# A change to a kernel

A Trainium2 kernel in raw Bass. Each change is traced through the code before it is run; then its result is given, and at the end why.

## The inputs

From the reference program:

~~~python
kernel_name = 'mk_gnn_resnorm_d2_gnn_r16_2f83c0'
~~~

The reference program's inputs, by name, type and shape:

~~~text
x: float32 [2500, 128]
src: int32 [82500]
dst: int32 [82500]
edge_attr_100: float32 [82500, 100]
edge_weight: float32 [82500]
L0_gnn_mlp_w1: float32 [6, 100, 128]
L0_gnn_mlp_b1: float32 [6, 128]
L0_gnn_mlp_w2: float32 [6, 128, 128]
L0_gnn_mlp_b2: float32 [6, 128]
L0_gnn_conv_w1: float32 [6, 128, 128]
L0_gnn_conv_w2: float32 [6, 128, 128]
L0_gnn_conv_b2: float32 [6, 128]
L0_gnn_lin_w: float32 [6, 128, 128]
L0_gnn_lin_b: float32 [6, 128]
L1_gnn_W1: float32 [3, 128, 128]
L1_gnn_b1: float32 [3, 128]
L1_gnn_W2: float32 [3, 128, 128]
L1_gnn_b2: float32 [3, 128]
L1_gnn_eps: float32 [3]
~~~

## The kernel

This version passes the check below. Parts that the changes do not touch are left out, as marked.

~~~python
import concourse.bass as bass
from concourse import mybir
from contextlib import ExitStack
import math
P = 128
N = 2500
E = 82500
F = 128
G = 100
L0 = 6
L1 = 3
TPG = 4
GE = TPG * P
S = 6
U = 18
Q = U // S
NG = -(-E // GE)
NIT = NG // U
assert NG % U == 0 and U % S == 0
EP = NG * GE
WIN = 32
KMAX = N // WIN + 1
CH = 512
NCH = -(-N // CH)
NP = NCH * CH
START_MAX = N
NCOL = N + WIN
NB = NP // P
# ... lines 29 to 34 stand in the diff
CUTOFF = 10.0
LN2 = math.log(2.0)
XCLAMP = 40.0
LN_EPS = 1e-5
EW_W1, EW_W2, EW_B1, EW_N = 0, F, 2 * F, 2 * F + 1
# ... lines 40 to 50 stand in the diff
        def psum(name, n):
            return [ctx.enter_context(nc.psum_tensor(f"{name}{i}", [P, 512], f32)) for i in range(n)]
        def sem(name):
            return ctx.enter_context(nc.semaphore(name))
        def slot_sems(name, n=S):
            return [sem(f"{name}{i}") for i in range(n)]
        hT = sb("hT", [P, NP])
        aggT = sb("aggT", [P, NP])
        ident = sb("ident", [P, P])
# ... lines 60 to 68 stand in the diff
        b2_rest = sb("b2_rest", [1, 2, F])
        b2_flat = sb("b2_flat", [1, 3, F], bf16)
        b2_parts = sb("b2_parts", [3, GE], bf16)
        node_w = sb("node_w", [P, NW_N])
        cb2_ln2 = sb("cb2_ln2", [P, 1])
# ... lines 74 to 77 left out
        base_f = sb("base_f", [P, NG])
        base_i = sb("base_i", [P, NG], i32)
        span_max = sb("span_max", [P, 1])
        span_i = sb("span_i", [P, 1], i32)
        span_s = sb("span_s", [P, 1], i32)
        passes = sb("passes", [P, 1], i32)
        counts = sb("counts", [P, NB + 1, NCOL], bf16)
        src_f = sb("src_f", [P, NG * TPG])
        scratch = counts[:, :, :].rearrange("p b n -> p (b n)").bitcast(f32)
# ... lines 87 to 92 stand in the diff
        ones_mat = sb("ones_mat", [P, P], bf16)
        rel_count = sb("rel_count", [P, BT])
# ... lines 95 to 98 left out
        attr = attr_buf[0:G]
        xT = attr_buf[:, 0:NCH, :].rearrange("p c n -> p (c n)")
        idx = sb("idx", [P, S, TPG], i32)
        rows = sb("rows", [P, S, GE])
        stage = rows[:, 0:NCH, :]
        rel_now = sb("rel_now", [P, U * TPG])
        cut_now = sb("cut_now", [P, U * TPG])
        win_now = sb("win_now", [P, WIN])
# ... lines 107 to 112 stand in the diff
        onehot = sb("onehot", [P, 2, HB * TPG, WIN])
        msg_flat = msg[:, :, :].rearrange("p b n -> p (b n)").bitcast(bf16)
        hi, mid, lo = parts = [src_hot[:, 0, :], src_hot[:, 1, :], msg_flat[:, 0:NP]]
        ps_h, ps_w, ps_a = (psum(name, 2) for name in ("ps_h", "ps_w", "ps_a"))
# ... lines 117 to 130 stand in the diff
                                                            ("mm2_", "msg_", "hot_", "agg_", "add_"))
        equal_done = slot_sems("equal_")
        exp_done = slot_sems("exp_")
        slices_set, win_set, count_slices = sem("slices_set"), sem("win_set"), sem("count_slices")
        tile_hot, tile_counted = slot_sems("tile_hot", TPG), slot_sems("tile_counted", TPG)
        count_added = sem("count_added")
        counts_ready = sem("counts_ready")
        hi_done, mid_done, lo_done, agg_sum, agg_in = (sem(s) for s in
            ("hi_done", "mid_done", "lo_done", "agg_sum", "agg_in"))
# ... lines 140 to 152 stand in the diff
        class Uses:
            def __init__(self, eng, n):
                self.eng, self.n, self.regs = eng, n, {}
            def value(self, u, scale=1, prime=1):
# ... lines 157 to 160 left out
            def wait(self, sems, u):
                self.eng.wait_ge(sems[u % S], self.value(u))
            def wait_count(self, sem, j):
                self.eng.wait_ge(sem, self.value(j * S))
            def wait_dma(self, sems, u, dmas=1):
                self.eng.wait_ge(sems[u % S], self.value(u, 16 * dmas, 0))
        def reached(c):
# ... lines 168 to 173 stand in the diff
        block = ctx.enter_context(nc.Block())
        @block.sync
        def _(sp):
# ... lines 177 to 184 stand in the diff
                    with sp.Fori(0, NIT) as it:
                        uses = Uses(sp, layer * (K * NIT) + k * NIT + it)
                        for u in range(U):
                            g = it * U + u
                            uses.wait(msg_done, u - S)
                            sp.dma_start(idx[:, u % S, :], src_d[bass.ds(g, 1)].rearrange("a p t -> (a p) t")
                                         ).then_inc(idx_in[u % S], 16)
                            if with_attr:
                                uses.wait(mm1_done, u - S)
# ... lines 194 to 215 stand in the diff
                sp.wait_ge(gin_w_free, g + 1)
                sp.dma_start(gin_w[:, :], gin_w_d[bass.ds(g, 1)].rearrange("a p t -> (a p) t")
                             ).then_inc(gin_w_in, 16)
                with sp.If(most > COUNT_MAX):
                    edge_loads(L0 + g, False)
# ... lines 221 to 239 stand in the diff
                        for u in range(U):
                            uses.wait_dma(idx_in, u)
                            uses.wait(msg_done, u - S)
# ... lines 243 to 257 stand in the diff
                pe.sem_inc(s, 1)
            def project(c, m, copied):
                pe.wait_ge(proj_copied, copied)
                for j in range(CH // P):
                    mm = pe.matmul(ps_t[c % 2][:, j * P:(j + 1) * P], hT[:, c * CH + j * P:c * CH + (j + 1) * P],
                                   m, start=True, stop=True)
                mm.then_inc(proj_done, 1)
# ... lines 265 to 269 left out
            K = load_passes(pe)
            def aggregate(uses, u, source):
                uses.wait(hot_done, u - u % HB)
                uses.wait(add_done, u - 2)
                for t in range(TPG):
                    mm = pe.matmul(ps_a[u % 2][:, 0:WIN], source[:, t * F:(t + 1) * F], onehot[:, u // HB % 2, u % HB * TPG + t, :],
                                   start=(t == 0), stop=(t == TPG - 1))
                mm.then_inc(agg_done[u % S], 1)
            def count_tile(uses, q):
# ... lines 279 to 282 left out
                for b in range(NB + 1):
                    src_side = src_hot[:, q % 2, b * P:(b + 1) * P] if b < NB else ones_mat[:, :]
                    mm = pe.matmul(ps_c[:, b * WIN:(b + 1) * WIN], src_side, dst_hot[:, j % 2, t, :],
# ... lines 286 to 295 stand in the diff
                                pe.wait_ge(b2_in, layer * (16 * TPG) + 16 * TPG)
                            if i < U:
                                uses.wait_dma(attr_in, i)
                                uses.wait(ssp_done, i - 2)
                                pe.matmul(ps_h[i % 2][:, :], edge_w[0:G, EW_W1:EW_W1 + F], attr[:, i % S, :],
                                          start=True, stop=True).then_inc(mm1_done[i % S], 1)
                            u = i - 2
                            if 0 <= u < U:
# ... lines 304 to 306 left out
                                for t in range(TPG):
                                    mm = pe.matmul(ps_w[u % 2][:, t * F:(t + 1) * F], hid[:, u % 3, t * P:(t + 1) * P],
                                                   edge_w[:, EW_W2:EW_W2 + F], start=False, stop=(t == TPG - 1))
                                mm.then_inc(mm2_done[u % S], 1)
                            u = i - 4
                            if u >= 0:
                                uses.wait(msg_done, u)
# ... lines 314 to 338 stand in the diff
                        pe.wait_ge(ln_sum, r * NCH + c + 1)
                        if c >= 2:
                            pe.wait_ge(ln_dev, r * NCH + c - 1)
                        pe.matmul(ps_h[c % 2][:, :], mean_mat[:, :], col(hT, c), start=True, stop=True
# ... lines 343 to 353 left out
            with pe.Fori(0, L1) as g:
# ... lines 355 to 365 left out
                with pe.Else():
                    for c in range(NCH):
                        for r, done in enumerate((hi_done, mid_done, lo_done)):
                            for b in range(NB):
# ... lines 370 to 376 left out
                                mm = pe.matmul(ps_t[c % 2][:, 0:reached(c)], parts[r][:, b * P:(b + 1) * P],
# ... lines 378 to 380 left out
                for c in range(NCH + 1):
# ... lines 382 to 387 left out
                    if c >= 1:
                        d = c - 1
                        pe.wait_ge(n_act, (g + L0) * NCH + d + 1)
                        if d >= 2:
                            pe.wait_ge(h_done, (g + L0) * NCH + d - 1)
                        pe.matmul(ps_w[d % 2][:, :], gin_w[:, GW_W2:GW_W2 + F], hid[:, d % 2, :],
                                  start=True, stop=True).then_inc(n_prod2, 1)
            layer_norm(1)
            for c in range(NCH):
                pe.wait_ge(ln_done, NCH + c + 1)
                project(c, ident[:, :], (L0 + L1 + 1) * NCH + c + 1)
# ... lines 399 to 442 stand in the diff
                        act.wait_ge(ln_dev, r * NCH + c + 1)
                        if c >= 2:
                            act.wait_ge(ln_var, r * NCH + c - 1)
                        act.activation(lg[:, c % 2, :], col(hT, c), ACT.Square).then_inc(ln_sq, 1)
                    if c >= 1:
# ... lines 448 to 451 left out
                        act.activation(ex[:, d % 2, :], ps_w[d % 2][:, :], ACT.Sqrt, bias=eps_col[:, :]
                                       ).then_inc(ln_std, 1)
            layer_norm(0)
            most = load_most_edges(act)
# ... lines 456 to 462 stand in the diff
                        if c < NCH:
                            act.wait_ge(proj_done, (g + (L0 + 1)) * NCH + c + 1)
                            act.copy(col(hi, c), ps_t[c % 2]).then_inc(hi_done, 1)
                        if c >= 1:
                            act.wait_ge(proj_copied, (g + (L0 + 1)) * NCH + c + 2)
                            act.copy(col(mid, c - 1), stage[:, c - 1, :]).then_inc(mid_done, 1)
                    act.wait_ge(agg_clear, g + (L0 + 1))
# ... lines 470 to 474 left out
                for c in range(NCH):
# ... lines 476 to 478 left out
                    act.activation(hid[:, c % 2, :], ps_h[c % 2][:, :], ACT.Relu,
                                   bias=gin_w[:, GW_B1:GW_B1 + 1]).then_inc(n_act, 1)
            layer_norm(1)
            for c in range(NCH):
                done = (L0 + L1 + 1) * NCH + c
# ... lines 484 to 487 left out
                act.dma_start(out_d[c * CH:c * CH + full * P, :].rearrange("(j p) f -> p j f", p=P),
                              stage[:, c, 0:full * F].rearrange("p (j f) -> p j f", f=F)).then_inc(out_done, 16)
# ... lines 490 to 493 left out
            act.wait_ge(out_done, 16 * (NCH + (1 if N % P else 0)))
        @block.vector
# ... lines 496 to 503 stand in the diff
            dve.wait_ge(pre, 1)
            grouped = dst_f[:, :].rearrange("p (g t) -> p g t", t=TPG)
            dve.tensor_reduce(base_f[:, :], grouped, AX.X, ALU.min)
# ... lines 507 to 512 stand in the diff
            dve.tensor_copy(src_f[:, :], src_i).then_inc(pre, 1)
            dve.wait_ge(ends_reduced, 1)
            dve.tensor_scalar(base_f[:, :], ends_all[:, 0, :], -1.0, None, ALU.mult).then_inc(pre, 1)
            dve.tensor_tensor(span, ends_all[:, 0, :], ends_all[:, 1, :], ALU.add).then_inc(pre, 1)
            dve.wait_ge(pre, 8)
            dve.tensor_reduce(span_max[:, :], span, AX.X, ALU.max).then_inc(pre, 1)
            dve.wait_ge(pre, 9)
            dve.tensor_copy(span_i[:, :], span_max[:, :]).then_inc(pre, 1)
            dve.wait_ge(pre, 10)
            dve.tensor_scalar(span_s[:, :], span_i[:, :], WIN.bit_length() - 1, None, ALU.arith_shift_right
                              ).then_inc(pre, 1)
            dve.wait_ge(pre, 11)
# ... lines 525 to 542 stand in the diff
                        t[:, first:first + tiles].unsqueeze(2).broadcast_to([P, tiles, WIN]))
            def match(u, signal):
                win, dst = windows_of(rel_now, u * TPG, HB * TPG)
                dve.tensor_tensor(onehot[:, u // HB % 2, :, :], win, dst, ALU.is_equal).then_inc(signal[u % S], 1)
# ... lines 547 to 566 left out
            def count_hot(uses, q):
                before = q - 2
                uses.wait_count(tile_counted[before % TPG], before // TPG)
                if q % TPG == 0:
                    win, dst = windows_of(rel_count, q, TPG)
# ... lines 572 to 574 left out
            def add_counts(uses, j, b):
# ... lines 576 to 579 left out
                dve.tensor_tensor(window, window, ps_c.rearrange("p (b w) -> p b w", w=WIN), ALU.add
                                  ).then_inc(count_added, 1)
            def iteration_slices(it, n):
# ... lines 583 to 589 stand in the diff
                    rest = b2_row[:, :] if r == 0 else b2_rest[:, r - 1, :]
                    dve.tensor_copy(b2_flat[:, r, :], rest).then_inc(b2_split, 1)
                    if r < 2:
# ... lines 593 to 600 stand in the diff
                        n = dve.snap(layer * (K * NIT) + k * NIT + it)
                        dve.wait_ge(win_set, (layer * K + k) * 2 + 2)
                        uses = Uses(dve, n)
# ... lines 604 to 609 stand in the diff
                                dve.tensor_scalar(xc[:, i % 2, :], ps_h[i % 2][:, :], edge_w[:, EW_B1:EW_B1 + 1],
                                                  XCLAMP, ALU.add, ALU.min).then_inc(clamp_done[i % S], 1)
                            u = i - 1
                            if 0 <= u < U:
                                uses.wait(log_done, u)
# ... lines 615 to 620 left out
                            if 0 <= u < U:
# ... lines 622 to 625 left out
                                dve.tensor_tensor(msg[:, u % 3, :], ps_w[u % 2][:, :], rows[:, u % S, :], ALU.mult
                                                  ).then_inc(msg_done[u % S], 1)
                                if u % HB == 0:
                                    weigh(uses, u)
                            if i in COUNT_STEP:
# ... lines 631 to 659 stand in the diff
                for c in range(NCH + 2):
                    if c < NCH:
# ... lines 662 to 664 left out
                    if c >= 2:
                        d = c - 2
                        dve.wait_ge(ln_std, r * NCH + d + 1)
                        dve.reciprocal(ex[:, d % 2, :], ex[:, d % 2, :]).then_inc(ln_inv, 1)
                        dve.wait_ge(ln_inv, r * NCH + d + 1)
                        dve.tensor_tensor(col(hT, d), col(hT, d), ex[:, d % 2, :], ALU.mult).then_inc(ln_done, 1)
                        if keep:
                            dve.wait_ge(ln_done, r * NCH + d + 1)
                            dve.tensor_copy(col(xT, d), col(hT, d)).then_inc(ln_keep, 1)
# ... lines 674 to 683 stand in the diff
            most = load_most_edges(dve)
            with dve.Fori(0, L1) as g:
                dve.wait_ge(gin_w_in, g * 16 + 16)
                dve.tensor_scalar(eps1[:, :], gin_w[:, GW_EPS:GW_EPS + 1], 1.0, None, ALU.add).then_inc(eps1_set, 1)
# ... lines 688 to 730 left out
def kernel(x, src, dst, edge_attr_100, edge_weight, L0_gnn_mlp_w1, L0_gnn_mlp_b1, L0_gnn_mlp_w2, L0_gnn_mlp_b2,
# ... lines 732 to 742 left out
    xT = np.ascontiguousarray(padded(arr(x), NP).T)
    src_g = np.ascontiguousarray(padded(arr(src), EP).reshape(NG, TPG, P).transpose(0, 2, 1))
    src_c = by_column(padded(arr(src), EP))
# ... lines 746 to 759 stand in the diff
    ident = np.eye(P, dtype=np.float32)
# ... lines 761 to 767 stand in the diff
        args.append(nc.dram_tensor(f"in_{name}", a.shape, mybir.dt.from_np(a.dtype), kind="ExternalInput").ap())
    out = nc.dram_tensor("out", (N, F), mybir.dt.float32, kind="ExternalOutput").ap()
    gnn_program(nc, *args, out)
    return run_bass_kernel_spmd(nc, [arrays], core_ids=[0]).results[0]["out"]
~~~

## The check

Each version is built for the chip and then run in the instruction-level simulator with its race detector on. The run must end, and the outputs must be finite and agree with the reference within bounds. A version can fail by a data race, a semaphore race, a deadlock, NaN or inf, wrong values, a read of memory that it has not written, or a refusal by the build. The simulator fills memory that was never written with NaN and refuses most reads of bytes that still belong to an earlier tile.

## Change 1, to the kernel above

~~~diff
--- before.py
+++ after.py
@@ -29,6 +29,8 @@
 HB = 2
 BG = NG // (L0 * NIT)
 BT = BG * TPG
+EARLY_AT = [(c + 1) * CH * NIT // N + 1 for c in range(NCH - 1)]
+assert len(set(EARLY_AT)) == NCH - 1 and EARLY_AT[-1] < NIT
 assert S % HB == 0 and U % HB == 0
 assert BG * L0 * NIT == NG and BG == Q
 COUNT_MAX = 255
@@ -40,11 +42,11 @@
 NW_CW2, NW_LIN, NW_NEXT, NW_CB2, NW_LB, NW_N = 0, F, 2 * F, 3 * F, 3 * F + 1, 3 * F + 2
 GW_W1, GW_W2, GW_B1, GW_B2, GW_EPS, GW_N = 0, F, 2 * F, 2 * F + 1, 2 * F + 2, 2 * F + 3
 COUNT_STEP = {1 + q + 2 * (q // TPG): q for q in range(BT)}
-def gnn_program(nc, xT_d, src_d, srcc_d, dst_d, ew_d, attr_d, edge_w_d, b2_d, first_w_d, node_w_d, gin_w_d, ident_d, iota_d, out_d):
+def gnn_program(nc, xT_d, src_d, srcc_d, dst_d, plan_d, ew_d, attr_d, edge_w_d, b2_d, first_w_d, node_w_d, gin_w_d, ident_d, iota_d, out_d):
     f32, i32, bf16, i16 = mybir.dt.float32, mybir.dt.int32, mybir.dt.bfloat16, mybir.dt.int16
     ACT, ALU, AX = mybir.ActivationFunctionType, mybir.AluOpType, mybir.AxisListType
     RMAX = bass.bass_isa.ReduceOp.max
-    table_d = nc.dram_tensor("node_table", [NP, F], f32, kind="Internal").ap()
+    table_d = [nc.dram_tensor(f"node_table{i}", [NP, F], f32, kind="Internal").ap() for i in range(2)]
     with ExitStack() as ctx:
         def sb(name, shape, dt=f32):
             return ctx.enter_context(nc.sbuf_tensor(name, shape, dt))
@@ -60,9 +62,13 @@
         mean_mat = sb("mean_mat", [P, P])
         ones3 = sb("ones3", [3, P], bf16)
         iota = sb("iota", [P, NP], i16)
-        half = sb("half", [P, 1])
+        half_col = sb("half_col", [P, 1])
         half_pi = sb("half_pi", [P, 1])
         eps_col = sb("eps_col", [P, 1])
+        plan = sb("plan", [P, NG + NIT])
+        early_now = sb("early_now", [P, NIT], i32)
+        slack = sb("slack", [P, 1])
+        sorted_dst = sb("sorted_dst", [P, 1])
         edge_w = sb("edge_w", [P, EW_N])
         b1_ln2 = sb("b1_ln2", [P, 1])
         b2_row = sb("b2_row", [1, F])
@@ -87,6 +93,10 @@
         dst_i, src_i, len_raw, len_mask = (scratch[:, i * NG * TPG:(i + 1) * NG * TPG] for i in range(4))
         dst_i, src_i = dst_i.bitcast(i32), src_i.bitcast(i32)
         ends, ends_all, span = (scratch[:, (4 * TPG + 2 * i) * NG:(4 * TPG + min(2 * i + 2, 5)) * NG] for i in range(3))
+        TABLES, ALL = (4 * TPG + 5) * NG, (NB + 1) * NCOL // 2
+        CLEAR_ACT = TABLES + 2 * NP
+        CLEAR_DVE = CLEAR_ACT + 5000
+        CLEAR_POOL = CLEAR_DVE + 4800
         ends, ends_all = (t.rearrange("p (a g) -> p a g", a=2) for t in (ends, ends_all))
         src_hot = sb("src_hot", [P, 2, NP], bf16)
         dst_hot = sb("dst_hot", [P, 2, TPG, WIN], bf16)
@@ -107,6 +117,7 @@
         xc = sb("xc", [P, 2, GE])
         first_w = xc[:, 1, 0:F]
         ex = sb("ex", [P, 2, GE])
+        stage_one = ex[:, 0, :]
         lg = sb("lg", [P, 2, GE])
         hid = sb("hid", [P, 3, GE])
         msg = sb("msg", [P, 3, GE])
@@ -117,14 +128,17 @@
         ps_pair = ctx.enter_context(nc.psum_tensor("ps_pair", [P, 1024], f32))
         ps_t = [ps_pair[:, 0:512], ps_pair[:, 512:1024]]
         ps_c = ps_pair[:, 0:(NB + 1) * WIN]
-        dst_in, first_in, consts_in, consts_set = sem("dst_in"), sem("first_in"), sem("consts_in"), sem("consts_set")
+        dst_in, first_in, plan_in, consts_in, consts_set = (sem(s) for s in
+            ("dst_in", "first_in", "plan_in", "consts_in", "consts_set"))
         pre = sem("pre")
         ends_reduced, cosine_done, ready = sem("ends_reduced"), sem("cosine_done"), sem("ready")
         edge_w_in, node_w_in, gin_w_in = sem("edge_w_in"), sem("node_w_in"), sem("gin_w_in")
         b2_split, b2_in = sem("b2_split"), sem("b2_in")
-        node_w_free, gin_w_free = sem("node_w_free"), sem("gin_w_free")
+        gin_w_free = sem("gin_w_free")
         b1_set, cb2_set, eps1_set = sem("b1_set"), sem("cb2_set"), sem("eps1_set")
-        table_in = slot_sems("table_in", NCH)
+        table_in = sem("table_in")
+        early_set, act_cleared, pool_cleared, dve_cleared = (sem(s) for s in
+            ("early_set", "act_cleared", "pool_cleared", "dve_cleared"))
         attr_in, idx_in, rows_in = slot_sems("attr_in"), slot_sems("idx_in"), slot_sems("rows_in")
         mm1_done, clamp_done, log_done, ssp_done = (slot_sems(s) for s in ("mm1_", "clamp_", "log_", "ssp_"))
         mm2_done, msg_done, hot_done, agg_done, add_done = (slot_sems(s) for s in
@@ -140,13 +154,13 @@
         proj_done, proj_copied = sem("proj_done"), sem("proj_copied")
         n_prod1, n_clamp, n_exp, n_act, n_ssp, n_prod2 = (sem(s) for s in
             ("n_prod1", "n_clamp", "n_exp", "n_act", "n_ssp", "n_prod2"))
-        x_in = sem("x_in")
+        x_in, h_kept = sem("x_in"), sem("h_kept")
         h_done, agg_clear, z_done = sem("h_done"), sem("agg_clear"), sem("z_done")
         ln_sum, ln_mean, ln_dev, ln_sq, ln_var, ln_std, ln_inv, ln_done, ln_keep = (sem(s) for s in
             ("ln_sum", "ln_mean", "ln_dev", "ln_sq", "ln_var", "ln_std", "ln_inv", "ln_done", "ln_keep"))
         out_done = sem("out_done")
         gate = sem("gate")
-        table_rows = table_d.rearrange("(c j p) f -> c p j f", j=CH // P, p=P)
+        table_rows = [t.rearrange("(c j p) f -> c p j f", j=CH // P, p=P) for t in table_d]
         def load_passes(eng):
             eng.wait_ge(ready, 1)
             return eng.value_load(passes[0:1, 0:1], min_val=1, max_val=KMAX)
@@ -168,6 +182,8 @@
             return min(CH, NCOL - c * CH)
         def col(t, c):
             return t[:, c * CH:(c + 1) * CH]
+        def load_early(eng, it, least=0):
+            return eng.value_load(early_now[0:1, bass.ds(it, 1)], min_val=least, max_val=NCH - 1)
         def load_most_edges(eng):
             eng.wait_ge(counts_ready, 1)
             return eng.value_load(most_edges_i[0:1, 0:1], min_val=0, max_val=COUNT_MAX + 1)
@@ -177,8 +193,19 @@
             sp.dma_start(dst_i, dst_d).then_inc(dst_in, 16)
             sp.dma_start(first_w, first_w_d).then_inc(first_in, 16)
             sp.dma_start(hT[:, :], xT_d).then_inc(first_in, 16)
+            sp.dma_start(plan[:, :], plan_d).then_inc(plan_in, 16)
             for t, s in ((len_raw, ew_d), (src_i, srcc_d), (ident, ident_d), (iota, iota_d)):
                 sp.dma_start(t[:, :], s).then_inc(consts_in, 16)
+            def edge_weights(layer):
+                sp.dma_start(edge_w[:, :], edge_w_d[bass.ds(layer, 1)].rearrange("a p t -> (a p) t")
+                             ).then_inc(edge_w_in, 16)
+                sp.dma_start(b2_row[:, :], b2_d[bass.ds(layer, 1)].rearrange("a p t -> (a p) t")
+                             ).then_inc(edge_w_in, 16)
+                sp.wait_ge(b2_split, layer * 5 + 5)
+                for t in range(TPG):
+                    sp.dma_start(b2_parts[:, t * F:(t + 1) * F], b2_flat[0:1, :, :]).then_inc(b2_in, 16)
+            sp.dma_start(node_w[:, :], node_w_d[0]).then_inc(node_w_in, 16)
+            edge_weights(0)
             K = load_passes(sp)
             def edge_loads(layer, with_attr):
                 with sp.Fori(0, K) as k:
@@ -194,22 +221,12 @@
                                 sp.dma_start(attr[:, u % S, :], attr_d[bass.ds(g, 1)].rearrange("a p t -> (a p) t")
                                              ).then_inc(attr_in[u % S], 16)
             with sp.Fori(0, L0) as layer:
-                sp.wait_ge(add_done[(U - 1) % S], layer * (K * (NIT * Q)) + 1)
-                sp.dma_start(edge_w[:, :], edge_w_d[bass.ds(layer, 1)].rearrange("a p t -> (a p) t")
-                             ).then_inc(edge_w_in, 16)
-                sp.dma_start(b2_row[:, :], b2_d[bass.ds(layer, 1)].rearrange("a p t -> (a p) t")
-                             ).then_inc(edge_w_in, 16)
-                sp.wait_ge(b2_split, layer * 5 + 5)
-                for t in range(TPG):
-                    sp.dma_start(b2_parts[:, t * F:(t + 1) * F], b2_flat[0:1, :, :]).then_inc(b2_in, 16)
-                sp.wait_ge(node_w_free, layer + 1)
-                sp.wait_ge(proj_done, layer * NCH + NCH)
-                sp.dma_start(node_w[:, :], node_w_d[bass.ds(layer, 1)].rearrange("a p t -> (a p) t")
-                             ).then_inc(node_w_in, 16)
                 edge_loads(layer, True)
+                sp.wait_ge(add_done[(U - 1) % S], (layer + 1) * (K * (NIT * Q)) + 1)
+                edge_weights(layer + 1)
             sp.wait_ge(add_done[(U - 1) % S], L0 * (K * (NIT * Q)) + 1)
             sp.dma_start(xT, xT_d).then_inc(x_in, 16)
-            sp.wait_ge(node_w_free, L0 + 1)
+            sp.wait_ge(node_w_in, 16 * (L0 + 1))
             sp.wait_ge(proj_done, (L0 + 1) * NCH)
             most = load_most_edges(sp)
             with sp.Fori(0, L1) as g:
@@ -221,19 +238,20 @@
         @block.gpsimd
         def _(pool):
             pool.memset(half_pi[:, :], math.pi / 2).then_inc(consts_set, 1)
-            pool.memset(half[:, :], 0.5).then_inc(consts_set, 1)
+            pool.memset(half_col[:, :], 0.5).then_inc(consts_set, 1)
             pool.memset(ones3[:, :], 1.0).then_inc(consts_set, 1)
             pool.memset(ones_mat[:, :], 1.0).then_inc(consts_set, 1)
             pool.memset(mean_mat[:, :], 1.0 / F).then_inc(consts_set, 1)
             pool.memset(eps_col[:, :], LN_EPS).then_inc(consts_set, 1)
+            pool.memset(scratch[:, CLEAR_DVE:CLEAR_POOL], 0.0).then_inc(pool_cleared, 1)
             pool.wait_ge(pre, 3)
             pool.partition_all_reduce(ends_all[:, :, :].rearrange("p a g -> p (a g)"),
                                       ends[:, :, :].rearrange("p a g -> p (a g)"), P, RMAX).then_inc(ends_reduced, 1)
+            pool.memset(scratch[:, CLEAR_POOL:ALL], 0.0).then_inc(pool_cleared, 1)
             K = load_passes(pool)
-            def gather(layer, tables):
-                for c in range(NCH):
-                    pool.wait_ge(table_in[c], tables * 16)
-                    pool.sem_inc(gate, 1)
+            def gather(layer, tables, half):
+                pool.wait_ge(table_in, tables * (16 * NCH))
+                pool.sem_inc(gate, 1)
                 with pool.Fori(0, K) as k:
                     with pool.Fori(0, NIT) as it:
                         uses = Uses(pool, layer * (K * NIT) + k * NIT + it)
@@ -243,15 +261,17 @@
                             pool.sem_inc(gate, 1)
                             for t in range(TPG):
                                 pool.indirect_dma_start(
-                                    out=rows[:, u % S, t * F:(t + 1) * F], out_offset=None, in_=table_d[:, :],
+                                    out=rows[:, u % S, t * F:(t + 1) * F], out_offset=None, in_=table_d[half][:, :],
                                     in_offset=bass.IndirectOffsetOnAxis(ap=idx[:, u % S, t:t + 1], axis=0),
                                 ).then_inc(rows_in[u % S], 16)
-            with pool.Fori(0, L0) as layer:
-                gather(layer, layer + 1)
+            with pool.Fori(0, L0 // 2) as pair:
+                for half in range(2):
+                    layer = pool.snap(pair * 2 + half)
+                    gather(layer, layer + 1, half)
             most = load_most_edges(pool)
             with pool.If(most > COUNT_MAX):
                 with pool.Fori(L0, L0 + L1) as layer:
-                    gather(layer, layer + 2)
+                    gather(layer, layer + 2, 0)
         @block.tensor
         def _(pe):
             for s in mm1_done + mm2_done + agg_done + tile_counted:
@@ -286,10 +306,29 @@
                                    start=(t == 0 and b % (512 // WIN) == 0), stop=(t == TPG - 1),
                                    skip_group_check=True)
                 mm.then_inc(tile_counted[t], 1)
+            def node_chunk(start, done):
+                pe.matmul(ps_h[0][:, :], node_w[:, NW_CW2:NW_CW2 + F], aggT[:, bass.ds(start, CH)],
+                          start=True, stop=True).then_inc(n_prod1, 1)
+                pe.wait_ge(n_ssp, done)
+                pe.matmul(ps_w[0][:, :], node_w[:, NW_LIN:NW_LIN + F], hid[:, 0, :], start=True, stop=True
+                          ).then_inc(n_prod2, 1)
+                pe.wait_ge(h_done, done)
+                pe.wait_ge(proj_copied, done + (NCH + 1))
+                for j in range(CH // P):
+                    mm = pe.matmul(ps_t[0][:, j * P:(j + 1) * P], hid[:, 1, j * P:(j + 1) * P],
+                                   node_w[:, NW_NEXT:NW_NEXT + F], start=True, stop=True)
+                mm.then_inc(proj_done, 1)
+            pe.wait_ge(early_set, 1)
             with pe.Fori(0, L0) as layer:
                 with pe.Fori(0, K) as k:
                     with pe.Fori(0, NIT) as it:
                         uses = Uses(pe, layer * (K * NIT) + k * NIT + it)
+                        with pe.If(load_early(pe, it) > 0):
+                            early = load_early(pe, it, 1)
+                            start = pe.snap(early * CH - CH)
+                            pe.wait_ge(node_w_in, layer * 16 + 16)
+                            uses.wait(add_done, -1)
+                            node_chunk(start, layer * NCH + early)
                         for i in range(U + 4):
                             if i == 0:
                                 pe.wait_ge(edge_w_in, layer * 32 + 32)
@@ -314,25 +353,30 @@
                                 aggregate(uses, u, msg[:, u % 3, :])
                             if i - 1 in COUNT_STEP:
                                 count_tile(uses, COUNT_STEP[i - 1])
-                pe.wait_ge(node_w_in, layer * 16 + 16)
-                pe.wait_ge(add_done[(U - 1) % S], (layer + 1) * (K * (NIT * Q)) + 1)
-                for c in range(NCH + 2):
-                    if c < NCH:
-                        if c >= 2:
-                            pe.wait_ge(n_ssp, layer * NCH + c - 1)
-                        pe.matmul(ps_h[c % 2][:, :], node_w[:, NW_CW2:NW_CW2 + F], col(aggT, c),
-                                  start=True, stop=True).then_inc(n_prod1, 1)
-                    d = c - 1
-                    if 0 <= d < NCH:
-                        pe.wait_ge(n_ssp, layer * NCH + d + 1)
-                        if d >= 2:
-                            pe.wait_ge(h_done, layer * NCH + d - 1)
-                        pe.matmul(ps_w[d % 2][:, :], node_w[:, NW_LIN:NW_LIN + F], hid[:, d % 2, :],
-                                  start=True, stop=True).then_inc(n_prod2, 1)
-                    d = c - 2
-                    if d >= 0:
-                        pe.wait_ge(h_done, layer * NCH + d + 1)
-                        project(d, node_w[:, NW_NEXT:NW_NEXT + F], layer * NCH + NCH + d + 1)
+                with pe.If(load_early(pe, NIT - 1) > 0):
+                    pe.wait_ge(node_w_in, layer * 16 + 16)
+                    pe.wait_ge(add_done[(U - 1) % S], (layer + 1) * (K * (NIT * Q)) + 1)
+                    node_chunk((NCH - 1) * CH, layer * NCH + NCH)
+                with pe.Else():
+                    pe.wait_ge(node_w_in, layer * 16 + 16)
+                    pe.wait_ge(add_done[(U - 1) % S], (layer + 1) * (K * (NIT * Q)) + 1)
+                    for c in range(NCH + 2):
+                        if c < NCH:
+                            if c >= 2:
+                                pe.wait_ge(n_ssp, layer * NCH + c - 1)
+                            pe.matmul(ps_h[c % 2][:, :], node_w[:, NW_CW2:NW_CW2 + F], col(aggT, c),
+                                      start=True, stop=True).then_inc(n_prod1, 1)
+                        d = c - 1
+                        if 0 <= d < NCH:
+                            pe.wait_ge(n_ssp, layer * NCH + d + 1)
+                            if d >= 2:
+                                pe.wait_ge(h_done, layer * NCH + d - 1)
+                            pe.matmul(ps_w[d % 2][:, :], node_w[:, NW_LIN:NW_LIN + F], hid[:, d % 2, :],
+                                      start=True, stop=True).then_inc(n_prod2, 1)
+                        d = c - 2
+                        if d >= 0:
+                            pe.wait_ge(h_done, layer * NCH + d + 1)
+                            project(d, node_w[:, NW_NEXT:NW_NEXT + F], layer * NCH + NCH + d + 1)
             def layer_norm(r):
                 for c in range(NCH + 1):
                     if c < NCH:
@@ -399,44 +443,76 @@
         @block.scalar
         def _(act):
             act.preload_act_table_set("natural_log_exp_and_others")
+            act.wait_ge(agg_clear, 1)
+            act.copy(scratch[:, TABLES:TABLES + NP], aggT[:, :]).then_inc(act_cleared, 1)
+            act.copy(scratch[:, TABLES + NP:CLEAR_ACT], aggT[:, :]).then_inc(act_cleared, 1)
             act.sem_inc(proj_copied, 2)
             for s in exp_done + log_done:
                 act.sem_inc(s, 1)
-            def project(table, c):
+            def store(rows_of_chunk, c, copies, half):
+                def to(table):
+                    act.wait_ge(proj_copied, copies + 2)
+                    act.dma_start(table_rows[table][bass.ds(c, 1)].rearrange("c p j f -> (c p) j f"),
+                                  rows_of_chunk.rearrange("p (j f) -> p j f", f=F)).then_inc(table_in, 16)
+                if isinstance(half, int):
+                    to(half)
+                else:
+                    with act.If(half > 0):
+                        to(1)
+                    with act.Else():
+                        to(0)
+            def project(table, c, half):
                 act.wait_ge(proj_done, table * NCH + c + 1)
                 act.copy(stage[:, c, :], ps_t[c % 2]).then_inc(proj_copied, 1)
-                act.wait_ge(proj_copied, table * NCH + c + 3)
-                act.dma_start(table_rows[c], stage[:, c, :].rearrange("p (j f) -> p j f", f=F)
-                              ).then_inc(table_in[c], 16)
+                store(stage[:, c, :], c, table * NCH + c + 1, half)
             for c in range(NCH):
-                project(0, c)
+                project(0, c, 0)
             act.wait_ge(consts_set, 6)
             act.wait_ge(pre, 4)
             act.activation(cut[:, :], cut[:, :], ACT.Sin, bias=half_pi[:, :], scale=-math.pi / CUTOFF
                            ).then_inc(cosine_done, 1)
             act.preload_act_table_set("natural_log_exp_and_others")
             K = load_passes(act)
+            def node_chunk(c, done, half):
+                act.wait_ge(n_clamp, done)
+                act.activation(xc[:, 0, :], xc[:, 0, :], ACT.Exp).then_inc(n_exp, 1)
+                act.wait_ge(n_exp, done)
+                act.activation(lg[:, 0, :], xc[:, 0, :], ACT.Ln, bias=half_col[:, :], scale=0.5).then_inc(n_act, 1)
+                act.wait_ge(proj_done, done + NCH)
+                act.wait_ge(table_in, (done + (NCH - 1)) * 16)
+                act.copy(stage_one, ps_t[0]).then_inc(proj_copied, 1)
+                store(stage_one, c, done + NCH, half)
+            act.wait_ge(early_set, 1)
             with act.Fori(0, L0) as layer:
+                next_half = act.snap((layer + 1) & 1)
                 with act.Fori(0, K) as k:
                     with act.Fori(0, NIT) as it:
                         uses = Uses(act, layer * (K * NIT) + k * NIT + it)
+                        with act.If(load_early(act, it) > 0):
+                            early = load_early(act, it, 1)
+                            node_chunk(act.snap(early - 1), layer * NCH + early, next_half)
                         for u in range(U):
                             uses.wait(clamp_done, u)
-                            act.activation(ex[:, u % 2, :], xc[:, u % 2, :], ACT.Exp).then_inc(exp_done[u % S], 1)
+                            act.activation(xc[:, u % 2, :], xc[:, u % 2, :], ACT.Exp).then_inc(exp_done[u % S], 1)
                             uses.wait(exp_done, u)
-                            act.activation(lg[:, u % 2, :], ex[:, u % 2, :], ACT.Ln, bias=half[:, :], scale=0.5
+                            act.activation(lg[:, u % 2, :], xc[:, u % 2, :], ACT.Ln, bias=half_col[:, :], scale=0.5
                                            ).then_inc(log_done[u % S], 1)
-                for c in range(NCH + 2):
-                    if c < NCH:
-                        act.wait_ge(n_clamp, layer * NCH + c + 1)
-                        act.activation(ex[:, c % 2, :], xc[:, c % 2, :], ACT.Exp).then_inc(n_exp, 1)
-                        act.wait_ge(n_exp, layer * NCH + c + 1)
-                        act.activation(lg[:, c % 2, :], ex[:, c % 2, :], ACT.Ln, bias=half[:, :], scale=0.5
-                                       ).then_inc(n_act, 1)
-                    if c >= 2:
-                        project(layer + 1, c - 2)
-            for c in range(NCH):
-                act.wait_ge(table_in[c], 16 * (L0 + 1))
+                with act.If(load_early(act, NIT - 1) > 0):
+                    node_chunk(NCH - 1, layer * NCH + NCH, next_half)
+                with act.Else():
+                    for c in range(NCH + 2):
+                        if c < NCH:
+                            act.wait_ge(n_clamp, layer * NCH + c + 1)
+                            act.activation(xc[:, c % 2, :], xc[:, c % 2, :], ACT.Exp).then_inc(n_exp, 1)
+                            act.wait_ge(n_exp, layer * NCH + c + 1)
+                            act.activation(lg[:, c % 2, :], xc[:, c % 2, :], ACT.Ln, bias=half_col[:, :], scale=0.5
+                                           ).then_inc(n_act, 1)
+                        if c >= 2:
+                            project(layer + 1, c - 2, next_half)
+                act.wait_ge(proj_done, layer * NCH + 2 * NCH)
+                act.dma_start(node_w[:, :], node_w_d[bass.ds(layer + 1, 1)].rearrange("a p t -> (a p) t")
+                              ).then_inc(node_w_in, 16)
+            act.wait_ge(table_in, (L0 + 1) * NCH * 16)
             def layer_norm(r):
                 for c in range(NCH + 1):
                     if c < NCH:
@@ -456,7 +532,7 @@
             with act.Fori(0, L1) as g:
                 with act.If(most > COUNT_MAX):
                     for c in range(NCH):
-                        project(g + (L0 + 1), c)
+                        project(g + (L0 + 1), c, 0)
                     act.sem_inc(agg_in, NCH)
                 with act.Else():
                     for c in range(NCH + 1):
@@ -496,8 +572,9 @@
         def _(dve):
             for s in clamp_done + ssp_done + msg_done + equal_done + hot_done + add_done + tile_hot + [count_added]:
                 dve.sem_inc(s, 1)
-            dve.sem_inc(node_w_free, 1)
             dve.sem_inc(gin_w_free, 1)
+            dve.sem_inc(h_kept, 1)
+            dve.memset(aggT[:, :], 0.0).then_inc(agg_clear, 1)
             dve.wait_ge(dst_in, 16)
             dst_f = rel
             dve.tensor_copy(dst_f[:, :], dst_i).then_inc(pre, 1)
@@ -507,6 +584,7 @@
             dve.tensor_reduce(ends[:, 1, :], grouped, AX.X, ALU.max).then_inc(pre, 1)
             dve.wait_ge(pre, 2)
             dve.tensor_scalar(ends[:, 0, :], base_f[:, :], -1.0, None, ALU.mult).then_inc(pre, 1)
+            dve.memset(scratch[:, CLEAR_ACT:CLEAR_DVE], 0.0).then_inc(dve_cleared, 1)
             dve.wait_ge(consts_in, 16 * 4)
             dve.tensor_scalar(cut[:, :], len_raw, 0.0, CUTOFF, ALU.max, ALU.min).then_inc(pre, 1)
             dve.tensor_scalar(len_mask, len_raw, 0.0, None, ALU.is_ge).then_inc(pre, 1)
@@ -525,18 +603,30 @@
             dve.tensor_scalar(passes[:, :], span_s[:, :], 1.0, None, ALU.add).then_inc(pre, 1)
             dve.wait_ge(pre, 12)
             dve.sem_inc(ready, 1)
+            dve.wait_ge(plan_in, 16)
+            dve.tensor_tensor(plan[:, 0:NG], base_f[:, :], plan[:, 0:NG], ALU.subtract).then_inc(pre, 1)
+            dve.tensor_scalar(sorted_dst[:, :], span_max[:, :], float(WIN), None, ALU.is_lt).then_inc(pre, 1)
+            dve.wait_ge(pre, 14)
+            dve.tensor_reduce(slack[:, :], plan[:, 0:NG], AX.X, ALU.min).then_inc(pre, 1)
+            dve.wait_ge(pre, 15)
+            dve.scalar_tensor_tensor(out=sorted_dst[:, :], in0=slack[:, :], scalar=0.0, in1=sorted_dst[:, :],
+                                     op0=ALU.is_ge, op1=ALU.mult).then_inc(pre, 1)
+            dve.wait_ge(pre, 16)
+            dve.tensor_scalar(early_now[:, :], plan[:, NG:NG + NIT], sorted_dst[:, :], None, ALU.mult
+                              ).then_inc(early_set, 1)
             dve.tensor_tensor(grouped, grouped, base_f[:, :].unsqueeze(2).broadcast_to([P, NG, TPG]),
                               ALU.subtract).then_inc(pre, 1)
             dve.scalar_tensor_tensor(out=len_raw, in0=len_raw, scalar=CUTOFF, in1=len_mask,
                                      op0=ALU.is_le, op1=ALU.mult).then_inc(pre, 1)
             dve.wait_ge(cosine_done, 1)
             dve.tensor_scalar(cut[:, :], cut[:, :], 1.0, 0.5, ALU.add, ALU.mult).then_inc(pre, 1)
-            dve.wait_ge(pre, 15)
+            dve.wait_ge(pre, 19)
             dve.tensor_tensor(cut[:, :], cut[:, :], len_raw, ALU.mult).then_inc(pre, 1)
-            dve.memset(aggT[:, :], 0.0).then_inc(agg_clear, 1)
-            dve.wait_ge(pre, 16)
-            dve.memset(scratch, 0.0).then_inc(pre, 1)
-            dve.wait_ge(pre, 17)
+            dve.wait_ge(pre, 20)
+            dve.memset(scratch[:, 0:TABLES], 0.0).then_inc(dve_cleared, 1)
+            dve.wait_ge(act_cleared, 2)
+            dve.wait_ge(pool_cleared, 2)
+            dve.wait_ge(dve_cleared, 2)
             K = load_passes(dve)
             def windows_of(t, first, tiles):
                 return (win_now[:, :].unsqueeze(1).broadcast_to([P, tiles, WIN]),
@@ -583,7 +673,7 @@
                 dve.tensor_copy(rel_now[:, :], rel[:, bass.ds(it * (U * TPG), U * TPG)]).then_inc(slices_set, 1)
                 dve.tensor_copy(cut_now[:, :], cut[:, bass.ds(it * (U * TPG), U * TPG)]).then_inc(slices_set, 1)
                 dve.wait_ge(slices_set, n * 2 + 2)
-            with dve.Fori(0, L0) as layer:
+            def prepare_edge_weights(layer):
                 dve.wait_ge(edge_w_in, layer * 32 + 32)
                 dve.tensor_scalar(b1_ln2[:, :], edge_w[:, EW_B1:EW_B1 + 1], -LN2, None, ALU.add).then_inc(b1_set, 1)
                 for r in range(3):
@@ -593,8 +683,27 @@
                         dve.wait_ge(b2_split, layer * 5 + 2 * r + 1)
                         dve.tensor_tensor(b2_rest[:, r, :], rest, b2_flat[:, r, :], ALU.subtract).then_inc(b2_split, 1)
                         dve.wait_ge(b2_split, layer * 5 + 2 * r + 2)
+            def node_chunk(start, done, next_layer=None):
+                dve.wait_ge(n_prod1, done)
+                dve.tensor_scalar(xc[:, 0, :], ps_h[0][:, :], node_w[:, NW_CB2:NW_CB2 + 1], XCLAMP, ALU.add, ALU.min
+                                  ).then_inc(n_clamp, 1)
+                dve.wait_ge(n_act, done)
+                dve.scalar_tensor_tensor(out=hid[:, 0, :], in0=ps_h[0][:, :], scalar=cb2_ln2[:, :],
+                                         in1=lg[:, 0, :], op0=ALU.add, op1=ALU.max).then_inc(n_ssp, 1)
+                dve.wait_ge(n_prod2, done)
+                dve.wait_ge(h_kept, done)
+                for out, signal in ((hid[:, 1, :], h_done), (hT[:, bass.ds(start, CH)], h_kept)):
+                    dve.scalar_tensor_tensor(out=out, in0=ps_w[0][:, :], scalar=node_w[:, NW_LB:NW_LB + 1],
+                                             in1=hT[:, bass.ds(start, CH)], op0=ALU.add, op1=ALU.add
+                                             ).then_inc(signal, 1)
+            prepare_edge_weights(0)
+            with dve.Fori(0, L0) as layer:
+                dve.wait_ge(node_w_in, layer * 16 + 16)
+                dve.tensor_scalar(cb2_ln2[:, :], node_w[:, NW_CB2:NW_CB2 + 1], -LN2, None, ALU.add
+                                  ).then_inc(cb2_set, 1)
                 with dve.Fori(0, K) as k:
                     dve.wait_ge(b1_set, layer + 1)
+                    dve.wait_ge(cb2_set, layer + 1)
                     dve.wait_ge(agg_clear, layer + 1)
                     window_starts(k, layer * K + k)
                     with dve.Fori(0, NIT) as it:
@@ -604,6 +713,9 @@
                         iteration_slices(it, n)
                         counted = dve.snap(layer * NIT + it)
                         count_slices_now(counted, n)
+                        with dve.If(load_early(dve, it) > 0):
+                            early = load_early(dve, it, 1)
+                            node_chunk(dve.snap(early * CH - CH), layer * NCH + early)
                         for i in range(U + 5):
                             if i < U:
                                 uses.wait(mm1_done, i)
@@ -631,29 +743,28 @@
                                 count_hot(uses, COUNT_STEP[i])
                             if i - 2 in COUNT_STEP and COUNT_STEP[i - 2] % TPG == TPG - 1:
                                 add_counts(uses, COUNT_STEP[i - 2] // TPG, counted)
-                dve.wait_ge(node_w_in, layer * 16 + 16)
-                dve.tensor_scalar(cb2_ln2[:, :], node_w[:, NW_CB2:NW_CB2 + 1], -LN2, None, ALU.add
-                                  ).then_inc(cb2_set, 1)
-                dve.wait_ge(cb2_set, layer + 1)
-                for c in range(NCH + 2):
-                    if c < NCH:
-                        dve.wait_ge(n_prod1, layer * NCH + c + 1)
-                        dve.tensor_scalar(xc[:, c % 2, :], ps_h[c % 2][:, :], node_w[:, NW_CB2:NW_CB2 + 1],
-                                          XCLAMP, ALU.add, ALU.min).then_inc(n_clamp, 1)
-                    if 1 <= c <= NCH:
-                        d = c - 1
-                        dve.wait_ge(n_act, layer * NCH + d + 1)
-                        dve.scalar_tensor_tensor(out=hid[:, d % 2, :], in0=ps_h[d % 2][:, :], scalar=cb2_ln2[:, :],
-                                                 in1=lg[:, d % 2, :], op0=ALU.add, op1=ALU.max).then_inc(n_ssp, 1)
-                    if c >= 2:
-                        d = c - 2
-                        dve.wait_ge(n_prod2, layer * NCH + d + 1)
-                        dve.scalar_tensor_tensor(out=col(hT, d), in0=ps_w[d % 2][:, :],
-                                                 scalar=node_w[:, NW_LB:NW_LB + 1], in1=col(hT, d),
-                                                 op0=ALU.add, op1=ALU.add).then_inc(h_done, 1)
-                dve.wait_ge(h_done, layer * NCH + NCH)
-                dve.sem_inc(node_w_free, 1)
+                with dve.If(load_early(dve, NIT - 1) > 0):
+                    node_chunk((NCH - 1) * CH, layer * NCH + NCH)
+                with dve.Else():
+                    for c in range(NCH + 2):
+                        if c < NCH:
+                            dve.wait_ge(n_prod1, layer * NCH + c + 1)
+                            dve.tensor_scalar(xc[:, c % 2, :], ps_h[c % 2][:, :], node_w[:, NW_CB2:NW_CB2 + 1],
+                                              XCLAMP, ALU.add, ALU.min).then_inc(n_clamp, 1)
+                        if 1 <= c <= NCH:
+                            d = c - 1
+                            dve.wait_ge(n_act, layer * NCH + d + 1)
+                            dve.scalar_tensor_tensor(out=hid[:, d % 2, :], in0=ps_h[d % 2][:, :], scalar=cb2_ln2[:, :],
+                                                     in1=lg[:, d % 2, :], op0=ALU.add, op1=ALU.max).then_inc(n_ssp, 1)
+                        if c >= 2:
+                            d = c - 2
+                            dve.wait_ge(n_prod2, layer * NCH + d + 1)
+                            dve.scalar_tensor_tensor(out=col(hT, d), in0=ps_w[d % 2][:, :],
+                                                     scalar=node_w[:, NW_LB:NW_LB + 1], in1=col(hT, d),
+                                                     op0=ALU.add, op1=ALU.add).then_inc(h_done, 1)
+                    dve.sem_inc(h_kept, NCH)
                 dve.memset(aggT[:, :], 0.0).then_inc(agg_clear, 1)
+                prepare_edge_weights(layer + 1)
             def layer_norm(r, keep):
                 for c in range(NCH):
                     dve.tensor_tensor(col(hT, c), col(hT, c), col(xT, c), ALU.add).then_inc(ln_sum, 1)
@@ -674,10 +785,11 @@
             uses = Uses(dve, L0 * (K * NIT))
             uses.wait_count(count_added, -1)
             dve.tensor_reduce(most_edges[:, :], counts[:, NB, 0:N], AX.X, ALU.max).then_inc(pre, 1)
-            dve.wait_ge(pre, 18)
+            dve.wait_ge(pre, 21)
             dve.tensor_scalar(most_edges_i[:, :], most_edges[:, :], float(COUNT_MAX + 1), None, ALU.min
                               ).then_inc(counts_ready, 1)
             dve.wait_ge(x_in, 16)
+            dve.wait_ge(h_kept, L0 * NCH + 1)
             dve.wait_ge(proj_done, (L0 + 1) * NCH)
             layer_norm(0, True)
             dve.wait_ge(ln_keep, NCH)
@@ -746,14 +858,21 @@
     dst_c = by_column(padded(arr(dst), EP, N))
     ew_c = by_column(padded(arr(edge_weight), EP))
     attr = np.ascontiguousarray(padded(arr(edge_attr_100), EP).reshape(NG, GE, G).transpose(0, 2, 1))
+    plan = np.zeros((P, NG + NIT), np.float32)
+    for c, it in enumerate(EARLY_AT):
+        plan[:, it * U:NG] = (c + 1) * CH
+        plan[:, NG + it] = c + 1
     w1 = np.zeros((L0, P, F), np.float32)
     w1[:, :G] = arr(L0_gnn_mlp_w1)
     edge_w = np.concatenate([w1, arr(L0_gnn_mlp_w2), arr(L0_gnn_mlp_b1)[:, :, None]], axis=2)
     first_w = np.ascontiguousarray(arr(L0_gnn_conv_w1)[0])
     next_w = np.roll(arr(L0_gnn_conv_w1), -1, axis=0)
+    edge_w = np.concatenate([edge_w, edge_w[:1]])
     b2_row = np.ascontiguousarray(arr(L0_gnn_mlp_b2)[:, None, :])
+    b2_row = np.concatenate([b2_row, b2_row[:1]])
     node_w = np.concatenate([arr(L0_gnn_conv_w2), arr(L0_gnn_lin_w), next_w, arr(L0_gnn_conv_b2)[:, :, None],
                              arr(L0_gnn_lin_b)[:, :, None]], axis=2)
+    node_w = np.concatenate([node_w, node_w[:1]])
     eps = np.ascontiguousarray(np.broadcast_to(arr(L1_gnn_eps)[:, None, None], (L1, P, 1)))
     gin_w = np.concatenate([arr(L1_gnn_W1), arr(L1_gnn_W2), arr(L1_gnn_b1)[:, :, None],
                             arr(L1_gnn_b2)[:, :, None], eps], axis=2)
@@ -761,7 +880,7 @@
     iota = np.ascontiguousarray(np.broadcast_to(np.arange(NP, dtype=np.int16), (P, NP)))
     nc = bacc.Bacc("TRN2", target_bir_lowering=False, num_devices=1)
     arrays, args = {}, []
-    for name, a in (("xT", xT), ("src", src_g), ("src_by_column", src_c), ("dst", dst_c), ("edge_len", ew_c), ("attr", attr),
+    for name, a in (("xT", xT), ("src", src_g), ("src_by_column", src_c), ("dst", dst_c), ("plan", plan), ("edge_len", ew_c), ("attr", attr),
                     ("edge_w", edge_w), ("b2_row", b2_row), ("first_w", first_w), ("node_w", node_w), ("gin_w", gin_w),
                     ("ident", ident), ("iota", iota)):
         arrays[f"in_{name}"] = a
~~~

### Trace

1. Hunks in order.
- EARLY_AT and its assertion are new.
- The signature gains `plan_d`. `table_d` becomes two DRAM tables.
- New SBUF: `plan`, `early_now`, `slack`, `sorted_dst`. `half` is renamed `half_col`.
- `scratch` is cut into clear regions. `stage_one = ex[:, 0, :]`.
- Semaphores: `node_w_free` goes and `table_in` becomes one. New are `plan_in`, `early_set`, three `*_cleared`, `h_kept`.
- SP: `edge_weights` moves to a prologue and the layer end. It loads only `node_w_d[0]`.
- Pool: two memsets, and gathers from `table_d[half]`.
- PE, ACT, DVE: `node_chunk` runs inside the edge loop, with an If/Else tail. Exp now works in place in `xc`.
- ACT loads the next `node_w`. DVE clears in parts, computes the plan, and prepares edge weights a layer ahead.
- Host: `plan`, plus a seventh entry of `edge_w`, `b2_row`, `node_w`.

2. Constants. NG = 162, NIT = 9, NCH = 5, Q = 3. EARLY_AT = [2, 4, 6, 8], distinct and below 9, so the assertion holds. With sorted destinations near 33 edges per node, group 36 starts near node 558 (need 512). Groups 72, 108, 144 start near 1117, 1675, 2234 (need 1024, 1536, 2048). Such inputs take the early path. The input draw is not printed, but this path is plainly the one the change is built for.

3. Scratch regions. ALL = 21·2532/2 = 26586 and TABLES = 21·162 = 3402. The cuts are 8522, 13522, 18322, 26586: contiguous and complete. ACT copies zeros from `aggT` after `agg_clear` 1. DVE waits `act_cleared` 2, `pool_cleared` 2, `dve_cleared` 2 before counting or adding, which also closes the later writes of `aggT` against ACT's reads. The region 0:TABLES is cleared after `pre` 20, when `len_raw`, `span` and `src_i` have been read.

4. `pre` counts: copy 1, max 2, negation 3, cut and mask 5, `src_f` 6, base and span 8, then 9 to 12. New: plan 13, sorted 14, slack 15, product 16, grouped 17, `len_raw` 18, cut 19 and 20, most edges 21. The waits 14, 15, 16, 19, 20, 21 agree. DVE never waits `early_set`, yet it waits `pre` 20 from a later DVE instruction. The Trainium skill's engine page gives VectorE a strict FIFO queue, so `early_now` is written by then. PE and ACT wait `early_set`.

5. Exp in place. Does clamp(i) overwrite `xc[i%2]` while Ln(i-2) reads it? At step i-1 DVE executed `uses.wait(log_done, u)` with u = i-2. For i = 2 that is log 0. Closed.

6. Early chunk at it = 2, layer 0: start 0, done 1. PE executes `uses.wait(add_done, -1)`, slot 5, the last add of iteration 1. All DVE readers of `ps_h[0]`, `ps_w[0]` and `ps_c` precede it, the last `add_counts` being at i = 18 and the add near i = 22. Later windows start at 512 or more, so `aggT[0:512]` is final. `proj_copied` must reach 1+6 = 7; it holds 2+5 = 7. For done = 2 it needs 8 and gets it.

7. `ps_t[0]` shares a bank with `ps_c`. Can count tile 0 overwrite it before ACT's copy? It is issued at PE step i = 2, after `uses.wait(ssp_done, 0)`. That needs ACT's Ln of u = 0, queued behind the copy. Closed. `hid[:, 1]`: DVE's ssp(1) comes after `mm1_done` of i = 0, which PE issues after the projection. Closed. `ps_w[0]` has a second reader, the statement into `hT`; the next mm2 write follows ssp(0), queued behind that statement. Closed too.

8. Tables. `table_in` stands at 80 after the first projection. ACT's chunk waits (done+4)·16 = 80 for done 1 and 96 for done 2, so one store is in flight and `ex[:, 0]` is free. Pool's wait for 80 cannot be met by a mixed set, since the next store starts only after 80. Layer 0 writes table 1 while table 0 is read; layer 5 writes table 0. The final wait is 7·80 = 560 and agrees.

9. Edge weights. SP's last `edge_weights(6)` reads the seventh entry and waits `b2_split` 35. DVE calls `prepare_edge_weights` seven times, giving 35. SP reloads after the layer's last add, when PE and DVE have finished reading `edge_w`. No cycle: SP needs only earlier loads to reach that add.

10. `node_w`. Formerly SP waited `node_w_free`, which followed `h_done` of every chunk, and then `proj_done`. Both block and wait are removed. Now ACT does
`act.wait_ge(proj_done, layer * NCH + 2 * NCH)` and then `act.dma_start(node_w[:, :], ...)`.
Who still reads `node_w`? On the early tail DVE issues two statements: `for out, signal in ((hid[:, 1, :], h_done), (hT[:, bass.ds(start, CH)], h_kept))`, both with `scalar=node_w[:, NW_LB:NW_LB + 1]`.

11. Follow layer 0, last chunk, done 5. DVE's first statement raises `h_done` to 5. PE waits `h_done` 5 and `proj_copied` 11, runs four matmuls and raises `proj_done` to 10. ACT waits `proj_done` 10 and `table_in` 144, copies, waits `proj_copied` 12, issues the store, waits `proj_done` 10 again and issues the `node_w` load. The second DVE statement signals only `h_kept`. `h_kept` is waited by DVE alone: in the next `node_chunk` and before `layer_norm`.

12. Does another edge reach ACT? `n_clamp` 5, `n_exp` 5 and PE's `n_ssp` and `h_done` all precede the second statement. `table_in` 144 is the previous chunk's store; `proj_copied` is ACT's own. Nothing carries completion of the second statement to PE or ACT. The DMA writes all of `node_w`, the NW_LB column included, while DVE may still read that column. The Else tail is clean, since its only reader of NW_LB signals `h_done`, which PE waits for.

13. In time the second statement likely ends before the DMA lands, because PE matmuls, an ACT copy and DMA latency intervene, so values would probably be right. A detector that goes by semaphore edges reports the pair regardless.

14. `h_kept` counts: prime 1, chunk `done` needs `done`; the Else adds 5. The wait L0·5+1 = 31 holds. SP's `node_w_in` wait of 112 matches seven loads. `cb2_ln2` is written after `node_w_in`. Its readers are on the same engine, behind the wait on `cb2_set`.

15. Weighing. Counts, regions, tables and banks hold. One unordered pair is left: DVE's `h_kept` statement reading `node_w[:, NW_LB]` against ACT's load of the next `node_w`, first met at the end of layer 0 on the early path. The forecast is a data race; the doubt is whether the detector goes by order or by time, and whether the inputs are sorted.

Verdict before the run: it fails with a data race (chance of passing: 30 in 100).

### Result

The version failed with a data race.

~~~text
RaceCondition: Single-core race (core 0)
WRITE(node_w) without proper synchronization with prior op READ(node_w) which is DVE instruction #1062, but this WRITE is only synchronized with DVE instructions through #1061. The current op is SDMA packets on HWDGE queue of Activation (qActDynamicHW) engines 0,1,2,3,4,5,6,7,8,9,10,11,12,13,14,15 (#10 on engine 0).
Prior Instruction I-4769 : DVE TensorScalarPtr out=[dt.float32@hT_set+2048:[[2560, 128], [1, 512]]] in=[dt.float32@ps_w0_set:[[512, 128], [1, 512]], dt.float32@node_w_set+385:[[386, 128], [1, 1]], dt.float32@hT_set+2048:[[2560, 128], [1, 512]]] op0=AluOpType.add reverse0=False op1=AluOpType.add reverse1=False apply_transpose=False is_tensor_scalar_addr=False is_scalar_tensor_tensor=True is_tensor_tensor_scan=False negate_second_output=False  update:S[h_kept]++1
Current Instruction I-3610 : ACT DMACopy out=[dt.float32@node_w_set:[[386, 128], [1, 386]], R64[Activation_bcreg0_lo:Activation_bcreg0_hi]] in=[dt.float32@in_node_w_set:R[Activation_tmp_3608][[386, 128], [1, 386]], R64[Activation_bcreg0_lo:Activation_bcreg0_hi]] queue=qActDynamicHW mode=Copy oob_is_err=True cce_op=AluOpType.bypass single_packet=False ant_dge_precooked=True  update:S[node_w_in]+=16
~~~

## Trying a fix

Step 12 found this. DVE #1062 is the `h_kept` statement into `hT`, offset 2048, reading `node_w` at column 385, NW_LB; the ACT load that raises `node_w_in` is ordered only through #1061, the `h_done` statement. ACT must also wait `h_kept` to the layer's full count.

~~~diff
--- before.py
+++ after.py
@@ -511,4 +511,5 @@
                             project(layer + 1, c - 2, next_half)
                 act.wait_ge(proj_done, layer * NCH + 2 * NCH)
+                act.wait_ge(h_kept, layer * NCH + NCH + 1)
                 act.dma_start(node_w[:, :], node_w_d[bass.ds(layer + 1, 1)].rearrange("a p t -> (a p) t")
                               ).then_inc(node_w_in, 16)
~~~

`h_kept` starts at 1 and gains 5 per layer on either tail, so the wait, 6 for layer 0, needs the last reader of NW_LB. DVE reaches it without the next `node_w`, so no cycle arises. The next increment follows DVE's wait on `node_w_in` and so follows ACT's wait. The tail with `h_done` keeps its order. The risk left is another race that this one hid, in the banks or the tables. Chance of passing: 82 in 100.

The patched version failed with a semaphore race.

~~~text
SemaphoreRace: The program ends on core 0 but no engine of the core is ordered after these semaphore increments. Wait for each on core 0 before the program ends (a plain Pool drain also waits for Pool's own DMAs):
  semaphore $113 b2_in: SP (I-391) (incremented it to 400), SP (I-392) (incremented it to 416), SP (I-393) (incremented it to 432), SP (I-394) (incremented it to 448)
~~~

### A second try, on top of the first

The first cause held: the `node_w` race is gone, and a second fault that it hid now shows. The message names SP's increments of `b2_in` to 400, 416, 432 and 448. Each `edge_weights` call issues TPG = 4 loads of 16, so 64 a call. The prologue call and six in the layer loop make 7·64 = 448. PE's wait, `layer * (16 * TPG) + 16 * TPG`, reaches at most 5·64 + 64 = 384, so the last four loads, of the seventh entry, have no waiter. Change 1 set this off by moving the loads a layer ahead. With these loads kept, a repair must order some engine after 448. SP issued the loads and already waits there for the equally surplus `node_w_in`, so its wait belongs beside that one. The seventh `edge_w_in` pair is waited for in `prepare_edge_weights(layer + 1)`.

~~~diff
--- before.py
+++ after.py
@@ -227,4 +227,5 @@
             sp.wait_ge(add_done[(U - 1) % S], L0 * (K * (NIT * Q)) + 1)
             sp.dma_start(xT, xT_d).then_inc(x_in, 16)
+            sp.wait_ge(b2_in, (L0 + 1) * (16 * TPG))
             sp.wait_ge(node_w_in, 16 * (L0 + 1))
             sp.wait_ge(proj_done, (L0 + 1) * NCH)
~~~

The new wait asks for 7·64 = 448, exactly the last increment named, and SP has issued all those loads by then. They depend on `b2_split` 35, which DVE reaches in its seventh preparation, so no cycle arises. No later increment of `b2_in` exists. The message lists no other semaphore, and it speaks of the program's end. What remains is a mismatch in the outputs, which may be compared only after this check. Chance of passing: 90 in 100.

The patched version passed the check.

The first run shows the `node_w` race gone; the second passes with both waits, so the `b2_in` wait was not run alone, nor was either version run on a chip. The patch cures both faults. It gives up ACT's freedom to issue the `node_w` load and go on before `h_kept` reaches the layer's count, and SP's freedom to issue the L1 loads before the last `b2_parts` loads land. The `b2_in` wait keeps the surplus loads of the seventh entry, which no layer uses, so it changes no output; it orders the program's end after them. "needs the last reader of NW_LB" fails on the Else tail: there `dve.sem_inc(h_kept, NCH)` meets the count, and `h_done` orders the readers.

## Why change 1 failed

A load may overwrite a buffer only after every reader's completion is ordered before it. The overview page of the Trainium skill calls unsynchronised concurrent access a real hazard. Before the change SP reloaded `node_w` after `node_w_free`, raised after all `h_done`, when each chunk had a single NW_LB reader.

The second fault has its own rule, which the message states: some engine must be ordered after each load's increment before the program ends. Before the change SP loaded only for the layer about to run, and PE waited for those loads.

The order on `node_w` is missing on a chip too. Whether values would go wrong is not run: matmuls, an ACT copy and DMA latency probably let the read finish first.

The trace in hindsight. Steps 10 to 12 decided it, and they hold. Recounted: `proj_done` 10, `proj_copied` 12 and `table_in` 144 for done 5 hold, as do 31 for `h_kept`, 112 for `node_w_in`, 35 for `b2_split` and 560 for `table_in`.

The result settles both doubts of step 15: the early path was taken, and the detector goes by semaphore order. Step 2 had guessed the sorted inputs. Step 9 did not ask who waits for the last `b2_in` increments of `edge_weights(6)`. The first try's run shows that this omission fails the check by itself. So step 15 was too wide where it wrote that one unordered pair is left: the last four `b2_in` loads were unordered with the program's end as well.

To carry over. When a buffer reload moves to another engine and a statement reading that buffer is split in two with different semaphores, check that the reload is ordered after the completion of every reader, directly or through a chain, and not only after the first. When loads move a layer ahead, check also that some engine is ordered after the increments of the last, surplus load before the program ends.
